# A change to a kernel

A Trainium2 kernel in Tile for eight cores. Each change is traced through the code before it is run; then its result is given, and at the end why.

## The inputs

From the reference program:

~~~python
kernel_name = 'mk_sandwich_d1_jaxref_r8_6a41fa'
~~~

The reference program's inputs, by name, type and shape, before any split over the cores:

~~~text
L0_attn_x: bfloat16 [16, 256, 128]
L0_attn_w_q: bfloat16 [128, 128]
L0_attn_b_q: bfloat16 [128]
L0_attn_w_k: bfloat16 [128, 128]
L0_attn_b_k: bfloat16 [128]
L0_attn_w_v: bfloat16 [128, 128]
L0_attn_b_v: bfloat16 [128]
L0_attn_w_o: bfloat16 [128, 128]
L0_attn_b_o: bfloat16 [128]
L0_ffn_gate_w: bfloat16 [32, 128]
L0_ffn_e_bias: bfloat16 [32]
L0_ffn_up_w: bfloat16 [32, 64, 128]
L0_ffn_down_w: bfloat16 [32, 128, 64]
L0_ffn_shared_up_w: bfloat16 [256, 128]
L0_ffn_shared_down_w: bfloat16 [128, 256]
~~~

## The kernel

This version passes the check below.

~~~python
from concourse import mybir
from concourse.masks import make_identity
AF = mybir.ActivationFunctionType
ALU = mybir.AluOpType
BF = mybir.dt.bfloat16
F32 = mybir.dt.float32
RS8 = 1.0 / (8.0 ** 0.5)
def input_shard_spec():
    return {"L0_attn_x": (("core_a", "core_b", "hbm"), None, None)}
class Emitter:
    def __init__(self, slots):
        self.slots = {k: [0.0] * n for k, n in slots.items()}
        self.nxt = {k: 0 for k in slots}
        self.held = {}
        self.eng = {}
        self.marks = {}
        self.live = []
    def add(self, prio, gen, at=0.0):
        self.live.append([at, prio, gen, None])
        self._advance(self.live[-1])
    def _advance(self, c):
        try:
            c[3] = next(c[2])
        except StopIteration:
            self.live.remove(c)
    def _start(self, c):
        eng, dur, o = c[3]
        t = max(c[0], self.eng.get(eng, 0.0))
        for m in o.get("after", ()):
            if m not in self.marks:
                return None
            t = max(t, self.marks[m])
        for key, pool in o.get("take", ()):
            ring = self.slots[pool]
            v = ring[self.nxt[pool] % len(ring)]
            if v is None:
                return None
            t = max(t, v)
        return t
    def run(self):
        while self.live:
            best = None
            for c in self.live:
                t = self._start(c)
                if t is not None and (best is None or (t, c[1]) < best[0]):
                    best = ((t, c[1]), c)
            (t, _), c = best
            eng, dur, o = c[3]
            for key, pool in o.get("take", ()):
                i = self.nxt[pool] % len(self.slots[pool])
                self.nxt[pool] += 1
                self.slots[pool][i] = None
                self.held[key] = (pool, i)
            end = t + dur
            self.eng[eng] = end
            for key in o.get("give", ()):
                pool, i = self.held.pop(key)
                self.slots[pool][i] = end + 0.1
            for m in o.get("mark", ()):
                self.marks[m] = end + 0.15
            c[0] = t + 0.02 if o.get("go") else end + (0.0 if eng == "-" else 0.15)
            self._advance(c)
def S(eng, dur, **o):
    return (eng, dur, o)
def kernel(tc, ins, outs):
    nc = tc.nc
    out = outs[0]
    with (
        tc.sbuf_pool(name="const", bufs=1) as cp,
        tc.sbuf_pool(name="work", bufs=3) as wp,
        tc.sbuf_pool(name="pts", bufs=4) as pp4,
        tc.psum_pool(name="ps_s", bufs=2) as ps_s,
        tc.psum_pool(name="ps_m", bufs=3) as ps_m,
        tc.psum_pool(name="ps_a", bufs=1) as ps_a,
    ):
        em = Emitter({"mm": 3, "sc": 2, "o": 1, "pt": 4})
        ident = cp.tile([128, 128], BF, name="ident")
        make_identity(nc, ident[:])
        eps = cp.tile([128, 1], F32, name="eps")
        nc.vector.memset(eps[:], 1e-5)
        nc.scalar.preload_act_table_set("natural_log_exp_and_others")
        x = cp.tile([128, 2, 2, 128], BF, name="x")
        nc.sync.dma_start(out=x[:], in_=ins["L0_attn_x"].rearrange("b (p tt) d -> p b tt d", tt=2))
        w4 = [cp.tile([128, 128], BF, name=f"w4_{n}") for n in "qkvo"]
        nc.scalar.dma_start(out=w4[0][:], in_=ins["L0_attn_w_q"][:, :])
        nc.sync.dma_start(out=w4[1][:], in_=ins["L0_attn_w_k"][:, :])
        brow = [cp.tile([1, 128], BF, name=f"br_{n}") for n in "qkvo"]
        nc.scalar.dma_start(out=brow[0][:], in_=ins["L0_attn_b_q"][:].unsqueeze(0))
        nc.sync.dma_start(out=brow[1][:], in_=ins["L0_attn_b_k"][:].unsqueeze(0))
        nc.sync.dma_start(out=w4[2][:], in_=ins["L0_attn_w_v"][:, :])
        nc.sync.dma_start(out=w4[3][:], in_=ins["L0_attn_w_o"][:, :])
        gate_n = cp.tile([32, 128], BF, name="gate_n")
        nc.gpsimd.dma_start(out=brow[2][:], in_=ins["L0_attn_b_v"][:].unsqueeze(0))
        nc.gpsimd.dma_start(out=brow[3][:], in_=ins["L0_attn_b_o"][:].unsqueeze(0))
        nc.gpsimd.dma_start(out=gate_n[:], in_=ins["L0_ffn_gate_w"][:, :])
        dz = cp.tile([128, 512], BF, name="dz")
        nc.vector.memset(dz[:], 0.0)
        onesrow = cp.tile([1, 128], BF, name="onesrow")
        nc.vector.memset(onesrow[:], 1.0)
        mhalf = cp.tile([128, 1], F32, name="mhalf")
        nc.vector.memset(mhalf[:], -0.5)
        WqA = cp.tile([128, 4, 32], BF, name="WqA")
        WqB = cp.tile([128, 4, 32], BF, name="WqB")
        WkA = cp.tile([128, 3, 4, 32], BF, name="WkA")
        WkB = cp.tile([128, 4, 32], BF, name="WkB")
        WvT = cp.tile([128, 128], BF, name="WvT")
        WoT = cp.tile([128, 128], BF, name="WoT")
        for t in (WqA, WqB, WkA, WkB):
            nc.vector.memset(t[:], 0.0)
        brp = cp.tile([1, 6, 4, 32], BF, name="brp")
        nc.vector.memset(brp[:], 0.0)
        for j in range(3):
            nc.vector.memset(brp[:, 2 + j, :, 24 + j:25 + j], 1.0)
        nc.vector.memset(brp[:, 5, :, 8:9], 1.0)
        Va = cp.tile([128, 4, 16, 9], BF, name="Va")
        nc.vector.memset(Va[:, :, :, 8:9], 1.0)
        nc.gpsimd.tensor_copy(out=brp[:, 0, :, 0:24], in_=brow[0][:, 0:96].rearrange("o (g y) -> o g y", g=4))
        nc.gpsimd.tensor_copy(out=brp[:, 1, :, 0:8], in_=brow[0][:, 96:128].rearrange("o (g y) -> o g y", g=4))
        for j in range(3):
            nc.gpsimd.tensor_copy(
                out=brp[:, 2 + j, :, 8 * j:8 * j + 8],
                in_=brow[1][:, 0:96].rearrange("o (g j y) -> o g j y", g=4, j=3)[:, :, j, :])
        nc.gpsimd.tensor_copy(out=brp[:, 5, :, 0:8], in_=brow[1][:, 96:128].rearrange("o (g y) -> o g y", g=4))
        ebias = cp.tile([128, 32], BF, name="ebias")
        nc.gpsimd.dma_start(out=ebias[:], in_=ins["L0_ffn_e_bias"][:].partition_broadcast(128))
        sup_n = cp.tile([128, 2, 128], BF, name="sup_n")
        nc.sync.dma_start(out=sup_n[:], in_=ins["L0_ffn_shared_up_w"].rearrange("(c p) d -> p c d", p=128))
        sdn_n = cp.tile([128, 256], BF, name="sdn_n")
        nc.sync.dma_start(out=sdn_n[:], in_=ins["L0_ffn_shared_down_w"][:, :])
        up_n = [cp.tile([128, 8, 128], BF, name=f"up_n{k}") for k in range(2)]
        dn_n = [cp.tile([128, 16, 64], BF, name=f"dn_n{k}") for k in range(2)]
        upv = ins["L0_ffn_up_w"].rearrange("(c two) i d -> (two i) c d", two=2)
        dnv = ins["L0_ffn_down_w"].rearrange("e h i -> h e i")
        for k in range(2):
            nc.sync.dma_start(out=up_n[k][:], in_=upv[:, 8 * k:8 * k + 8, :])
        for k in range(2):
            nc.sync.dma_start(out=dn_n[k][:], in_=dnv[:, 16 * k:16 * k + 16, :])
        upT = [cp.tile([128, 8, 128], BF, name=f"upT{k}") for k in range(2)]
        dnT = [cp.tile([128, 8, 128], BF, name=f"dnT{k}") for k in range(2)]
        supT = cp.tile([128, 2, 128], BF, name="supT")
        sdnT = cp.tile([128, 2, 128], BF, name="sdnT")
        gateT = cp.tile([128, 32], BF, name="gateT")
        xn = [cp.tile([128, 2, 128], BF, name=f"xn{b}") for b in range(2)]
        xnT = [cp.tile([128, 256], BF, name=f"xnT{b}") for b in range(2)]
        QK = [[cp.tile([128, 256], BF, name=f"QK{i}_{b}") for i in range(6)] for b in range(2)]
        bcol = cp.tile([128, 6], F32, name="bcol")
        mine = cp.tile([128, 4, 128], BF, name="mine")
        Wl = (WqA[:], WqB[:], WkA[:, 0], WkA[:, 1], WkA[:, 2], WkB[:])
        def heat(dst, n=512):
            nc.tensor.matmul(out=dst[:, 0:n], lhsT=dz[:, 0:128], rhs=dz[:, 0:n], start=True, stop=True)
        def mm(shape, dt=F32):
            return ps_m.tile(shape, dt, name="mm")
        def stats(src_list, tag, fine=True):
            n = len(src_list)
            mv = wp.tile([128, n, 2], F32, name=f"mv_{tag}")
            for i, s in enumerate(src_list):
                st = wp.tile([128, 6], F32, name=f"st_{tag}")
                yield S("V", 0.2)
                nc.vector.bn_stats(out=st[:], in_=s)
                yield S("V", 0.08)
                nc.vector.bn_aggr(out=mv[:, i, :], in_=st[:])
            return mv
        def rstd_of(var, n, tag, act):
            r = wp.tile([128, n], F32, name=f"rs_{tag}")
            if act:
                l = wp.tile([128, n], F32, name=f"ln_{tag}")
                yield S("A", 0.19)
                nc.scalar.activation(out=l[:], in_=var, func=AF.Ln, bias=eps[:], scale=1.0)
                yield S("A", 0.1)
                nc.scalar.activation(out=r[:], in_=l[:], func=AF.Exp, scale=-0.5)
            else:
                ve = wp.tile([128, n], F32, name=f"ve_{tag}")
                yield S("G", 0.18)
                nc.gpsimd.tensor_scalar_add(ve[:], var, 1e-5)
                yield S("G", 0.5)
                nc.gpsimd.tensor_tensor(out=r[:], in0=ve[:], in1=mhalf[:, 0:n], op=ALU.pow)
            return r
        def front(b):
            mv = yield from stats([x[:, b, i, :] for i in range(2)], f"l1{b}")
            rstd = yield from rstd_of(mv[:, :, 1], 2, f"l1{b}", True)
            for i in range(2):
                yield S("V", 0.22)
                nc.vector.tensor_scalar(out=xn[b][:, i, :], in0=x[:, b, i, :], scalar1=mv[:, i, 0:1],
                                        scalar2=rstd[:, i:i + 1], op0=ALU.subtract, op1=ALU.mult)
            yield S("P", 0.2, take=[(f"xt{b}", "mm")])
            xt = mm([128, 2, 128], BF)
            for i in range(2):
                nc.tensor.transpose(xt[:, i, :], xn[b][:, i, :], ident[:])
            yield S("V", 0.2, give=[f"xt{b}"], mark=[f"xnT{b}"])
            nc.vector.tensor_copy(out=xnT[b][:], in_=xt[:].rearrange("d i p -> d (i p)"))
            for n, (i, e) in enumerate(zip((0, 2, 3, 4, 1, 5), "VAVAVA" if b == 0 else "VVVVVV")):
                yield S("P", 0.2, take=[((b, "pj", i), "mm")], after=["w_q" if i < 2 else "w_k"], go=True)
                pp = mm([128, 256])
                nc.tensor.matmul(out=pp[:], lhsT=Wl[i].rearrange("d g y -> d (g y)"), rhs=xnT[b][:], start=True, stop=True)
                em.add(1 if b == 0 else 3, evac_qk(b, i, e, pp), em.eng["P"] + 0.2)
        def evac_qk(b, i, e, pp):
            yield S(e, 0.38, give=[(b, "pj", i)], after=["bcol"], mark=[f"qk{b}{i}"])
            if e == "V":
                nc.vector.tensor_scalar_add(QK[b][i][:], pp[:], bcol[:, i:i + 1])
            else:
                nc.scalar.activation(out=QK[b][i][:], in_=pp[:], func=AF.Identity, bias=bcol[:, i:i + 1], scale=1.0)
        def vproj(b):
            yield S("P", 0.3, take=[(b, "mm")], after=[f"xnT{b}", "w_v"])
            vp = mm([128, 2, 128])
            for i in range(2):
                nc.tensor.matmul(out=vp[:, i, :], lhsT=onesrow[:], rhs=brow[2][:], start=True, stop=False)
                nc.tensor.matmul(out=vp[:, i, :], lhsT=xnT[b][:, 128 * i:128 * i + 128], rhs=WvT[:], start=False, stop=True)
            yield S("V", 0.33, give=[b], mark=[f"v{b}"])
            nc.vector.tensor_copy(out=Va[:, 2 * b:2 * b + 2, :, 0:8], in_=vp[:].rearrange("p i (h y) -> p i h y", h=16))
        def weights_q():
            yield S("P", 0.1, take=[("wq", "mm")])
            wt = mm([128, 128], BF)
            nc.tensor.transpose(wt[:], w4[0][:], ident[:])
            yield S("A", 0.13)
            nc.scalar.activation(out=WqA[:, :, 0:24], in_=wt[:, 0:96].rearrange("d (g y) -> d g y", g=4), func=AF.Copy)
            yield S("A", 0.08, give=["wq"], mark=["w_q"])
            nc.scalar.activation(out=WqB[:, :, 0:8], in_=wt[:, 96:128].rearrange("d (g y) -> d g y", g=4), func=AF.Copy)
        def weights_k():
            yield S("P", 0.1, take=[("wk", "mm")])
            wt = mm([128, 128], BF)
            nc.tensor.transpose(wt[:], w4[1][:], ident[:])
            for j in range(3):
                yield S("A", 0.08)
                nc.scalar.activation(
                    out=WkA[:, j, :, 8 * j:8 * j + 8],
                    in_=wt[:, 0:96].rearrange("d (g j y) -> d g j y", g=4, j=3)[:, :, j, :], func=AF.Copy)
            yield S("A", 0.08, give=["wk"], mark=["w_k"])
            nc.scalar.activation(out=WkB[:, :, 0:8], in_=wt[:, 96:128].rearrange("d (g y) -> d g y", g=4), func=AF.Copy)
            yield S("P", 0.3, take=[("bc", "o")])
            bc_ps = ps_a.tile([128, 16, 9], F32, name="o")[:, 0, :]
            for i in range(6):
                nc.tensor.matmul(out=bc_ps[:, i:i + 1], lhsT=brp[:, i, :, :].rearrange("o g y -> o (g y)"),
                                 rhs=onesrow[:, 0:1], start=True, stop=True)
            yield S("A", 0.07, give=["bc"], mark=["bcol"])
            nc.scalar.copy(out=bcol[:], in_=bc_ps[:, 0:6])
        def weights_v():
            yield S("P", 0.1, take=[("wv", "mm")])
            wt = mm([128, 128], BF)
            nc.tensor.transpose(wt[:], w4[2][:], ident[:])
            yield S("V", 0.13, give=["wv"], mark=["w_v"])
            nc.vector.tensor_copy(out=WvT[:], in_=wt[:])
        def weights_f():
            yield S("P", 0.6, take=[("wf", "mm")])
            t = mm([128, 6, 128], BF)
            nc.tensor.transpose(t[:, 5, :], w4[3][:], ident[:])
            for c in range(2):
                nc.tensor.transpose(t[:, c, :], sup_n[:, c, :], ident[:])
                nc.tensor.transpose(t[:, 2 + c, :], sdn_n[:, 128 * c:128 * c + 128], ident[:])
            nc.tensor.transpose(t[:, 4, 0:32], gate_n[:], ident[0:32, 0:32])
            yield S("V", 0.13, mark=["w_o"])
            nc.vector.tensor_copy(out=WoT[:], in_=t[:, 5, :])
            yield S("V", 0.08, mark=["w_g"])
            nc.vector.tensor_copy(out=gateT[:], in_=t[:, 4, 0:32])
            yield S("V", 0.2)
            nc.vector.tensor_copy(out=supT[:], in_=t[:, 0:2, :])
            yield S("V", 0.2, give=["wf"], mark=["w_s"])
            nc.vector.tensor_copy(out=sdnT[:], in_=t[:, 2:4, :])
        def weights_b(name, src, dst, k):
            yield S("P", 0.5, take=[((name, k), "mm")])
            t = mm([128, 8, 128], BF)
            for c in range(8):
                nc.tensor.transpose(t[:, c, :], src[k][:, c, :], ident[:])
            yield S("V", 0.6, give=[(name, k)], mark=[f"{name}{k}"])
            nc.vector.tensor_copy(out=dst[k][:], in_=t[:])
        def hidx(r, slot):
            return 3 * r + slot if slot < 3 else 12 + r
        o_tile = {}
        def attention(u):
            b = u // 2
            Qs = (QK[b][0], QK[b][0], QK[b][0], QK[b][1])
            Ks = (QK[b][2], QK[b][3], QK[b][4], QK[b][5])
            for w, (hf, rp) in enumerate(((0, 0), (0, 1), (1, 0), (1, 1))):
                yield S("P", 0.5, take=[((u, "sc", w), "sc")], go=True,
                        after=[f"qk{b}{i}" for i in ((0, 2, 3) if hf == 0 else (1, 4, 5))])
                sp = ps_s.tile([128, 2, 2, 2, 128], F32, name="sc")
                heat(sp[:, 0].rearrange("p a b c -> p (a b c)"))
                for st in range(2):
                    for si in range(2):
                        for ri in range(2):
                            r, slot = 2 * rp + ri, 2 * hf + si
                            nc.tensor.matmul(out=sp[:, ri, si, st, :], lhsT=Ks[slot][32 * r:32 * r + 32, 128 * st:128 * st + 128],
                                             rhs=Qs[slot][32 * r:32 * r + 32, 128 * (u % 2):128 * (u % 2) + 128], start=True, stop=True)
                em.add(1, wave(u, w, hf, rp, sp), em.eng["P"] + 0.15)
        def wave(u, w, hf, rp, sp):
            b = u // 2
            yield S("A", 0.9, take=[((u, "pt", w), "pt")], give=[(u, "sc", w)])
            pt = pp4.tile([128, 2, 2, 2, 128], BF, name="pt")
            nc.scalar.activation(out=pt[:], in_=sp[:], func=AF.Exp, scale=RS8)
            yield S("P", 0.4, take=[((u, "o"), "o")] if w == 0 else [], after=[f"v{b}"] + ([f"av{u}{w - 1}"] if w else []),
                    give=[(u, "pt", w)], mark=[f"av{u}{w}"])
            if w == 0:
                o_tile[u] = ps_a.tile([128, 16, 9], F32, name="o")
            for ri in range(2):
                for si in range(2):
                    h = hidx(2 * rp + ri, 2 * hf + si)
                    for st in range(2):
                        nc.tensor.matmul(out=o_tile[u][:, h, :], lhsT=pt[:, ri, si, st, :], rhs=Va[:, 2 * b + st, h, :],
                                         start=(st == 0), stop=(st == 1))
        def shared(u, hT, box):
            yield S("P", 0.2, take=[((u, "shp"), "mm")], after=["w_s"])
            shp = mm([128, 2, 128])
            for c in range(2):
                nc.tensor.matmul(out=shp[:, c, :], lhsT=supT[:, c, :], rhs=hT[:], start=True, stop=True)
            shr = wp.tile([128, 2, 128], BF, name="shr")
            yield S("A", 0.27, give=[(u, "shp")])
            nc.scalar.activation(out=shr[:], in_=shp[:], func=AF.Relu)
            shH = wp.tile([128, 2, 128], BF, name="shH")
            yield S("G", 0.63)
            nc.gpsimd.tensor_tensor(out=shH[:], in0=shr[:], in1=shr[:], op=ALU.mult)
            yield S("P", 0.2, take=[((u, "fs"), "mm")])
            fs = mm([128, 128])
            for c in range(2):
                nc.tensor.matmul(out=fs[:], lhsT=shH[:, c, :], rhs=sdnT[:, c, :], start=(c == 0), stop=(c == 1))
            fsb = wp.tile([128, 128], F32, name="fsb")
            yield S("A", 0.16, give=[(u, "fs")], mark=[f"fsb{u}"])
            nc.scalar.activation(out=fsb[:], in_=fs[:], func=AF.Copy)
            box["fsb"] = fsb
        def denom(u, sC, box):
            wsel = wp.tile([128, 32], F32, name="wsel")
            ws = wp.tile([128, 1], F32, name="ws")
            yield S("V", 0.1)
            nc.vector.scalar_tensor_tensor(out=wsel[:], in0=sC[:], scalar=1.0, in1=sC[:], op0=ALU.mult, op1=ALU.mult, accum_out=ws[:])
            wse = wp.tile([128, 1], F32, name="wse")
            yield S("V", 0.07)
            nc.vector.tensor_scalar(out=wse[:], in0=ws[:], scalar1=1e-20, scalar2=0.4, op0=ALU.add, op1=ALU.mult)
            rw = wp.tile([128, 1], F32, name="rw")
            yield S("V", 0.07, mark=[f"rw{u}"])
            nc.vector.reciprocal(rw[:], wse[:])
            box["rw"] = rw
        def chain(u):
            act = u >= 2
            box = {}
            rec = wp.tile([128, 16], F32, name="rec")
            yield S("V", 0.17, after=[f"av{u}3"])
            o_ps = o_tile[u]
            nc.vector.reciprocal(rec[:], o_ps[:, :, 8])
            ob = wp.tile([128, 16, 8], BF, name="ob")
            yield S("V", 0.2, give=[(u, "o")])
            nc.vector.tensor_tensor(out=ob[:], in0=o_ps[:, :, 0:8], in1=rec[:].unsqueeze(2).to_broadcast([128, 16, 8]), op=ALU.mult)
            yield S("P", 0.1, take=[((u, "ot"), "mm")])
            ot = mm([128, 128], BF)
            nc.tensor.transpose(ot[:], ob[:].rearrange("p h y -> p (h y)"), ident[:])
            oT = wp.tile([128, 128], BF, name="oT")
            yield S("V", 0.13, give=[(u, "ot")])
            nc.vector.tensor_copy(out=oT[:], in_=ot[:])
            yield S("P", 0.2, take=[((u, "y"), "mm")], after=["w_o"])
            y = mm([128, 128])
            nc.tensor.matmul(out=y[:], lhsT=onesrow[:], rhs=brow[3][:], start=True, stop=False)
            nc.tensor.matmul(out=y[:], lhsT=oT[:], rhs=WoT[:], start=False, stop=True)
            mv2 = yield from stats([y[:]], "l2")
            rs2 = yield from rstd_of(mv2[:, :, 1], 1, "l2", act)
            w = wp.tile([128, 128], F32, name="w")
            yield S("V", 0.26, give=[(u, "y")])
            nc.vector.scalar_tensor_tensor(out=w[:], in0=y[:], scalar=rs2[:], in1=x[:, u // 2, u % 2, :], op0=ALU.mult, op1=ALU.add)
            em.add(6, residual(u, w, mv2, rs2, box), em.eng["V"])
            mv = yield from stats([w[:]], "l3")
            rstd = yield from rstd_of(mv[:, :, 1], 1, "l3", act)
            hb = wp.tile([128, 128], BF, name="hb")
            yield S("V", 0.26)
            nc.vector.tensor_scalar(out=hb[:], in0=w[:], scalar1=mv[:, 0, 0:1], scalar2=rstd[:], op0=ALU.subtract, op1=ALU.mult)
            yield S("P", 0.1, take=[((u, "ht"), "mm")])
            ht = mm([128, 128], BF)
            nc.tensor.transpose(ht[:], hb[:], ident[:])
            hT = wp.tile([128, 128], BF, name="hT")
            yield S("V", 0.13, give=[(u, "ht")])
            nc.vector.tensor_copy(out=hT[:], in_=ht[:])
            yield S("P", 0.1, take=[((u, "lg"), "mm")], after=["w_g"])
            lg = mm([128, 32])
            nc.tensor.matmul(out=lg[:], lhsT=hT[:], rhs=gateT[:], start=True, stop=True)
            ab = wp.tile([128, 32], F32, name="ab")
            yield S("A", 0.08)
            nc.scalar.activation(out=ab[:], in_=lg[:], func=AF.Abs)
            ea = wp.tile([128, 32], F32, name="ea")
            yield S("A", 0.12)
            nc.scalar.activation(out=ea[:], in_=ab[:], func=AF.Exp, scale=-1.0)
            l0 = wp.tile([128, 32], F32, name="l0")
            yield S("A", 0.12)
            nc.scalar.activation(out=l0[:], in_=ea[:], func=AF.Ln, bias=1.0, scale=1.0)
            nl = wp.tile([128, 32], F32, name="nl")
            yield S("V", 0.1, give=[(u, "lg")])
            nc.vector.scalar_tensor_tensor(out=nl[:], in0=lg[:], scalar=0.0, in1=l0[:], op0=ALU.min, op1=ALU.subtract)
            ss = wp.tile([128, 32], F32, name="ss")
            yield S("A", 0.12)
            nc.scalar.activation(out=ss[:], in_=nl[:], func=AF.Exp, scale=0.5)
            em.add(3, shared(u, hT, box), em.eng["A"])
            sg = wp.tile([128, 32], F32, name="sg")
            yield S("V", 0.1)
            nc.vector.tensor_tensor(out=sg[:], in0=ss[:], in1=ss[:], op=ALU.mult)
            sc = wp.tile([128, 8, 4], F32, name="scb")
            yield S("V", 0.1)
            nc.vector.tensor_tensor(out=sc[:].rearrange("p g k -> p (g k)"), in0=sg[:], in1=ebias[:], op=ALU.add)
            mx = wp.tile([128, 8, 2], F32, name="mx")
            yield S("V", 0.09)
            nc.vector.tensor_tensor(out=mx[:], in0=sc[:, :, 0:2], in1=sc[:, :, 2:4], op=ALU.max)
            g3 = wp.tile([128, 8, 3], F32, name="g3")
            yield S("V", 0.09)
            nc.vector.tensor_tensor(out=g3[:, :, 1:3], in0=sc[:, :, 0:2], in1=sc[:, :, 2:4], op=ALU.add)
            yield S("V", 0.08)
            nc.vector.tensor_tensor(out=g3[:, :, 0], in0=mx[:, :, 0], in1=mx[:, :, 1], op=ALU.add)
            gs = wp.tile([128, 8], F32, name="gs")
            yield S("V", 0.1)
            nc.vector.tensor_reduce(out=gs[:], in_=g3[:], axis=mybir.AxisListType.X, op=ALU.max)
            g8 = wp.tile([128, 8], F32, name="g8")
            yield S("V", 0.08)
            nc.vector.max(out=g8[:], in_=gs[:])
            mk = wp.tile([128, 32], F32, name="mk")
            yield S("V", 0.16)
            nc.vector.scalar_tensor_tensor(out=mk[:].rearrange("p (g k) -> p g k", g=8),
                                           in0=gs[:].unsqueeze(2).to_broadcast([128, 8, 4]), scalar=g8[:, 3:4],
                                           in1=sc[:], op0=ALU.is_ge, op1=ALU.mult)
            t8 = wp.tile([128, 8], F32, name="t8")
            yield S("V", 0.1)
            nc.vector.max(out=t8[:], in_=mk[:])
            sC = wp.tile([128, 32], F32, name="sC")
            yield S("V", 0.16)
            nc.vector.scalar_tensor_tensor(out=sC[:], in0=mk[:], scalar=t8[:, 5:6], in1=ss[:], op0=ALU.is_ge, op1=ALU.mult)
            em.add(5, denom(u, sC, box), em.eng["V"] + 0.5)
            HT = [wp.tile([128, 8, 128], BF, name=f"HT{k}") for k in range(2)]
            for k in range(2):
                g = wp.tile([128, 2, 512], BF, name=f"g{k}")
                for j in range(2):
                    yield S("P", 0.3, take=[((u, "hp", k, j), "mm")], after=[f"w_u{k}"], go=True)
                    hp = mm([128, 8, 64])
                    nc.tensor.matmul(out=hp[:].rearrange("p e i -> p (e i)"), lhsT=hT[:],
                                     rhs=upT[k][:, 4 * j:4 * j + 4, :].rearrange("d c i -> d (c i)"), start=True, stop=True)
                    em.add(2, gate(u, k, j, hp, g, sC), em.eng["P"] + 0.15)
                em.add(2, flip(u, k, g, HT[k]), em.eng["P"])
            yield S("-", 0.0, after=[f"HT{u}0", f"HT{u}1", "w_d0", "w_d1"])
            yield S("P", 0.9, take=[((u, "f"), "mm")])
            f = mm([128, 128])
            for c in range(16):
                nc.tensor.matmul(out=f[:], lhsT=HT[c // 8][:, c % 8, :], rhs=dnT[c // 8][:, c % 8, :], start=(c == 0), stop=(c == 15))
            ft = wp.tile([128, 128], F32, name="ft")
            yield S("V", 0.26, give=[(u, "f")], after=[f"fsb{u}", f"rw{u}", f"x1{u}"])
            nc.vector.scalar_tensor_tensor(out=ft[:], in0=f[:], scalar=box["rw"][:], in1=box["fsb"][:], op0=ALU.mult, op1=ALU.add)
            mv = yield from stats([ft[:]], "l4")
            rstd = yield from rstd_of(mv[:, :, 1], 1, "l4", act)
            z = wp.tile([128, 128], F32, name="z4")
            yield S("V", 0.26)
            nc.vector.tensor_scalar(out=z[:], in0=ft[:], scalar1=mv[:, 0, 0:1], scalar2=rstd[:], op0=ALU.subtract, op1=ALU.mult)
            if u < 3:
                yield S("G", 0.4)
                nc.gpsimd.tensor_tensor(out=mine[:, u, :], in0=z[:], in1=box["x1"][:], op=ALU.add)
            else:
                yield S("V", 0.2)
                nc.vector.tensor_tensor(out=mine[:, u, :], in0=z[:], in1=box["x1"][:], op=ALU.add)
        def residual(u, w, mv2, rs2, box):
            sh = wp.tile([128, 1], F32, name="sh")
            yield S("G", 0.15)
            nc.gpsimd.tensor_tensor(out=sh[:], in0=mv2[:, :, 0], in1=rs2[:], op=ALU.mult)
            x1 = wp.tile([128, 128], F32, name="x1")
            yield S("G", 0.3, mark=[f"x1{u}"])
            nc.gpsimd.tensor_scalar(out=x1[:], in0=w[:], scalar1=sh[:], scalar2=None, op0=ALU.subtract)
            box["x1"] = x1
        def gate(u, k, j, hp, g, sC):
            e0 = 16 * k + 8 * j
            yield S("V", 0.6, give=[(u, "hp", k, j)], mark=[f"g{u}{k}{j}"])
            nc.vector.scalar_tensor_tensor(out=g[:, j, :].rearrange("p (e i) -> p e i", e=8), in0=hp[:], scalar=0.0,
                                           in1=sC[:, e0:e0 + 8].unsqueeze(2).to_broadcast([128, 8, 64]),
                                           op0=ALU.max, op1=ALU.mult)
        def flip(u, k, g, HTk):
            yield S("P", 0.5, take=[((u, "T", k), "mm")], after=[f"g{u}{k}0", f"g{u}{k}1"])
            t = mm([128, 8, 128], BF)
            for c in range(8):
                nc.tensor.transpose(t[:, c, :], g[:, c // 4, 128 * (c % 4):128 * (c % 4) + 128], ident[:])
            yield S("A", 0.9, give=[(u, "T", k)], mark=[f"HT{u}{k}"])
            nc.scalar.activation(out=HTk[:], in_=t[:], func=AF.Square)
        def warmup():
            for i in range(2):
                yield S("P", 2.0, take=[(("wu", i), "sc")])
                sp = ps_s.tile([128, 2, 512], F32, name="sc")
                for j in range(5):
                    heat(sp[:, j % 2, :])
                yield S("-", 0.0, give=[("wu", i)])
        em.add(0, warmup(), 0.3)
        em.add(0, front(0), 2.4)
        em.add(1, weights_q(), 2.8)
        em.add(1, weights_k(), 3.0)
        em.add(2, weights_v(), 3.6)
        em.add(2, vproj(0), 4.0)
        em.add(3, front(1), 3.0)
        em.add(4, vproj(1), 8.0)
        em.add(2, weights_f(), 9.5)
        dn_v = [d[:].rearrange("h (c two) i -> h c (two i)", two=2) for d in dn_n]
        for i, (name, src, dst) in enumerate((("w_u", up_n, upT), ("w_d", dn_v, dnT))):
            for k in range(2):
                em.add(2, weights_b(name, src, dst, k), 11.0 + 3.0 * i + 1.5 * k)
        def attn_all():
            for u in range(4):
                yield from attention(u)
        em.add(0, attn_all(), 5.0)
        for u in range(4):
            em.add(2.5 + 0.01 * u, chain(u), 8.0)
        em.run()
        every = cp.tile([128, 8, 512], BF, name="every")
        with tc.collective(replica_groups=[list(range(8))], shared_outs=[every[:]], sems=1) as cc:
            (recv,) = cc.sems
            inc = cc.remote_dma_broadcast_einops(every[:], mine[:].rearrange("p u d -> p (u d)"), remote_sem=recv, repeat="R p f -> S p R f")
            cc.wait_inc(recv, inc, acquire=[every[:]])
        for b in range(2):
            (nc.sync if b else nc.scalar).dma_start(out=out.rearrange("(r b) (p tt) d -> b p r (tt d)", b=2, tt=2)[b],
                                                    in_=every[:, :, 256 * b:256 * b + 256])
~~~

## The check

Each version is built for the chip and then run in the instruction-level simulator with its race detector on. The run must end, and the outputs must be finite and agree with the reference within bounds. A version can fail by a data race, a semaphore race, a deadlock, NaN or inf, wrong values, a read of memory that it has not written, or a refusal by the build. The simulator fills memory that was never written with NaN and refuses most reads of bytes that still belong to an earlier tile. Tile gives a tile its slot at its first write; tiles of one tag take their slots in the order in which the code first writes them, while other ready work may be reordered; a deadlock over slots is found when the kernel is built.

## Change 1, to the kernel above

~~~diff
--- before.py
+++ after.py
@@ -44,6 +44,8 @@
                 t = self._start(c)
                 if t is not None and (best is None or (t, c[1]) < best[0]):
                     best = ((t, c[1]), c)
+            if best is None:
+                raise RuntimeError(f"emission stuck: {[(c[1], c[3]) for c in self.live]} {self.slots} {self.held}")
             (t, _), c = best
             eng, dur, o = c[3]
             for key, pool in o.get("take", ()):
@@ -426,12 +428,12 @@
                     em.add(2, gate(u, k, j, hp, g, sC), em.eng["P"] + 0.15)
                 em.add(2, flip(u, k, g, HT[k]), em.eng["P"])
             yield S("-", 0.0, after=[f"HT{u}0", f"HT{u}1", "w_d0", "w_d1"])
-            yield S("P", 0.9, take=[((u, "f"), "mm")])
+            yield S("P", 0.9, take=[((u, "f"), "mm")], after=[f"fsb{u}", f"rw{u}", f"x1{u}"])
             f = mm([128, 128])
             for c in range(16):
                 nc.tensor.matmul(out=f[:], lhsT=HT[c // 8][:, c % 8, :], rhs=dnT[c // 8][:, c % 8, :], start=(c == 0), stop=(c == 15))
             ft = wp.tile([128, 128], F32, name="ft")
-            yield S("V", 0.26, give=[(u, "f")], after=[f"fsb{u}", f"rw{u}", f"x1{u}"])
+            yield S("V", 0.26, give=[(u, "f")])
             nc.vector.scalar_tensor_tensor(out=ft[:], in0=f[:], scalar=box["rw"][:], in1=box["fsb"][:], op0=ALU.mult, op1=ALU.add)
             mv = yield from stats([ft[:]], "l4")
             rstd = yield from rstd_of(mv[:, :, 1], 1, "l4", act)
@@ -466,13 +468,15 @@
             yield S("A", 0.9, give=[(u, "T", k)], mark=[f"HT{u}{k}"])
             nc.scalar.activation(out=HTk[:], in_=t[:], func=AF.Square)
         def warmup():
-            for i in range(2):
-                yield S("P", 2.0, take=[(("wu", i), "sc")])
-                sp = ps_s.tile([128, 2, 512], F32, name="sc")
-                for j in range(5):
-                    heat(sp[:, j % 2, :])
-                yield S("-", 0.0, give=[("wu", i)])
-        em.add(0, warmup(), 0.3)
+            yield S("P", 3.4, take=[("wu", "sc")])
+            sp = ps_s.tile([128, 2, 512], F32, name="sc")
+            for j in range(8):
+                heat(sp[:, j % 2, :])
+            for j in range(15):
+                yield S("P", 0.21)
+                heat(sp[:, j % 2, :])
+            yield S("-", 0.0, give=["wu"])
+        em.add(9, warmup(), 0.3)
         em.add(0, front(0), 2.4)
         em.add(1, weights_q(), 2.8)
         em.add(1, weights_k(), 3.0)
~~~

### Trace

**Step 1. Hunks in order.**
- Hunk 1: `Emitter.run` gains a `RuntimeError` when no live generator can start. It touches no chip memory.
- Hunk 2: in `chain`, `after=[f"fsb{u}", f"rw{u}", f"x1{u}"]` moves from the `ft` step on V to the `f` step on P. It touches the tag `mm` (3 slots) and the emission order.
- Hunk 3: `warmup` takes one `sc` tile instead of two. It emits 8 heats, then 15 single heats as separate steps, then gives the slot. Its priority goes from 0 to 9. It touches `ps_s`, banks, the tag `sc` and the PE order.

**Step 2. The new raise.** It stands after the `for c in self.live` loop, inside `while self.live`, and before `(t, _), c = best`. The earlier code would have failed there on unpacking `None`. So the line only matters if emission sticks, which steps 3 to 5 examine. The names `c[1]`, `c[3]`, `self.slots` and `self.held` all exist.

**Step 3. Keys and generator order in `warmup`.** The first step has `take=[("wu", "sc")]`, which unpacks as key `"wu"`, pool `"sc"`. `run` sets `held["wu"] = ("sc", 0)`, and `_advance` then emits the tile and eight heats. The last step's `give=["wu"]` pops that key. Other keys are `"wq"`, `"wk"`, `"wv"`, `"wf"`, `"bc"`, `"xt0"`, `"xt1"`, integers and tuples, so nothing collides. The variable `sp` lives in the generator frame across yields.

The loops: for j=0..7, `sp[:, j % 2, :]` alternates halves 0,1,...,1. For j=0..14 it again goes 0,1,...,0, with j=7 at half 1 and j=14 at half 0. Each half is 512 fp32 = 2 KiB, exactly one bank, and each heat writes N=512. Every index is in range, and `start=True` overwrites without needing earlier contents. The operand `dz` is memset before `em.run()`.

**Step 4. Can the longer-held `sc` slot be taken by attention too early?** The ring has two slots. Warm-up takes index 0, so `nxt` is 1. Wave (0,0) takes index 1 and makes `nxt` 2. Wave (0,1) wants index 0, which stays `None` until warm-up gives it. `_start` returns None there, so attention cannot emit its second tile before the last heat. A middle trip, wave (1,0), is the fifth attention tile and uses index 1 again; the last, (3,3), uses index 0. At Tile level the first writes of `sc` are warm-up, then the waves in order, and every warm-up access precedes wave (0,1)'s first write in the code. The slot release therefore depends only on earlier PE instructions.

Could priority 9 starve warm-up for ever? The comparison is on `(t, c[1])`, with priority only a tie break. Its next step needs no mark and no slot, so `_start` always returns a time. When other P work runs out or waits, warm-up is chosen. The other generators are finite, so the give arrives.

**Step 5. Does any `mm` holder now wait on another `mm` take?** The holders one by one:
- `xt`, `vp`, `wt`, `t`, `ot`, `ht`, `shp` and `fs` are freed by a V or A copy that waits for no later slot.
- `pp` waits for `bcol`. That needs `weights_k` and the `o` slot. `weights_k` takes its `mm` slot around 3.8, when P leaves the 3.4 block that began at 0.3. `front(0)` starts at 2.4 and must pass two statistics, Ln, Exp and two normalisations, reaching about 4.6 before `xt`. So `wq`, `wk` and `wv` take slots 0, 1, 2, and `xt` takes slot 0 again after `wq` is given. `pj0` comes after `wk` has its slot; nothing circles.
- `y` waits for statistics and rstd; `lg` waits for three A steps; `hp` waits for V with `sC` already emitted; flip's `t` waits for A.
- `f` previously held a slot while waiting for `fsb`, whose producer `shared` itself takes two `mm` slots. Now `f` takes its slot only once those marks exist.

The marks have producers free of `f`: `residual` uses G, `denom` uses V, and `shared` needs `w_s`, hT and `mm` slots. Hunk 2 thus removes a hold-and-wait and adds none.

**Step 6. Are `box["rw"]` and `box["fsb"]` filled before use?** `ft` reads both after its own step. The mark is set in `run`, and the same iteration's `_advance` emits the reciprocal or copy and assigns the box. `f` cannot start before the marks, and the `ft` step follows `f` in the same generator. `box["x1"]` is used later still. All three exist.

**Step 7. Work tiles with three buffers and four chains.** The new order could put a fourth tile of a tag ahead of a reader from chain 0. Take `fsb`: its fourth write waits for `ft` of chain 0, which waits for `f(0)` and an `mm` slot. If `fs(3)` were emitted before `f(0)`, it would hold one `mm` slot. A cycle over the `mm` slots would need `f(0)` to find the other two held as well. By the model's durations, four attentions take about 4 each. `fs(3)` comes roughly 9 to 10 after chain 3 starts (near 24 or later, with contention), while `f(0)` comes about 16 after chain 0 starts near 12. The margin is several units, and chain 0 also has the lower priority number, which wins ties. `fsb(0)` is normally ready well before both `HT` marks, so the moved marks add little delay.

For `x1`, chain 3's write may come near `mine` of chain 0. It blocks no PSUM slot, since `w` has already released `y`; other ready work may pass it. `HT0` and `HT1` of chain 3 come far after `f(0)`. The exact order cannot be fully tabulated by hand, so a small deadlock risk remains.

**Step 8. Banks and races.** `sc` is 4 KiB, two banks; two slots make 4 banks, plus 3 for `mm` and 1 for `o`: 8, unchanged. An `mm` tile `[128, 8, 128]` BF is 2 KiB. Late heats hit slot 0 while ScalarE reads slot 1, in other banks, so the Trainium skill's bank-collision rule on PSUM is kept. When wave (0,1) reuses slot 0, both writers are TensorE; the skill states that matmuls start and complete in program order. Heat values are never read.

A heat clears `has_written` over its own bank only, as the PSUM page states. The open accumulation groups (`y`, `vp`, `f`, `fs`, `o_tile`) lie in other banks, so interleaved heats do not disturb them.

**Step 9. Weighing.** Arithmetic is untouched, and no new operand is introduced. The riskiest new access is the late heat into `sp` while other PE groups are open; it closes on `give=["wu"]` with the ring check `if v is None`. The residual doubt is a slot cycle from the shifted emission order, which hunk 2 makes less likely. The forecast is a pass.

Verdict before the run: it passes the check (chance of passing: 88 in 100).

### Result

The version deadlocked.

~~~text
concourse.bass_interp.DeadlockException: Deadlock detected!
Tile x1_862 (needed by I-870, InstTensorScalarPtr from kernel.py::455) is waiting for a slot of tag 'x1' (without tag= or offset=, a tile's tag is its name) of pool 'work' (bufs=3); all of that tag's slots are held by x1_753, x1_799, x1_810.
Tile hT_935 (needed by I-946, InstTensorCopy from kernel.py::368) is waiting for a slot of tag 'hT' (without tag= or offset=, a tile's tag is its name) of pool 'work' (bufs=3); all of that tag's slots are held by hT_813, hT_845, hT_865.
If the tiles on a line above must be live at the same time, raise bufs= for their tag or give some of them another tag.
Core 0, ins I-954, InstMatmult from kernel.py::371 deadlocked waiting for instruction I-946, InstTensorCopy from kernel.py::368 to complete in instruction I-954
Core 0, ins I-965, InstActivation from kernel.py::374 deadlocked waiting for instruction I-954, InstMatmult from kernel.py::371 to complete in instruction I-965
Core 0, ins I-971, InstMatmult from kernel.py::426 deadlocked waiting for instruction I-954, InstMatmult from kernel.py::371 to start in instruction I-971
Core 0, ins I-972, InstActivation from kernel.py::377 deadlocked waiting for instruction I-965, InstActivation from kernel.py::374 to complete in instruction I-972
Core 0, ins I-980, InstMatmult from kernel.py::426 deadlocked waiting for instruction I-971, InstMatmult from kernel.py::426 to start in instruction I-980
Core 0, ins I-982, InstActivation from kernel.py::380 deadlocked waiting for instruction I-972, InstActivation from kernel.py::377 to complete in instruction I-982
Core 0, ins I-987, InstTensorScalarPtr from kernel.py::460 deadlocked waiting for instruction I-971, InstMatmult from kernel.py::426 to complete in instruction I-987
Core 0, ins I-987, InstTensorScalarPtr from kernel.py::460 deadlocked waiting for instruction I-954, InstMatmult from kernel.py::371 to start in instruction I-987
[cut]
~~~

## Trying a fix

Step 7 saw the fourth `x1` but let other work pass it. I-870 (line 455, GpSimd) writes chain 3's x1_862 while x1_753, x1_799 and x1_810 are held; each ends at its `mine` addition, and chain 0's is GpSimd work emitted later. Likewise hT_935, for I-946, finds three `hT` held. I-954 (`lg`) waits for I-946, and I-971 (`hp`) queues behind I-954. I-971 precedes chain 3's I-982 (`l0`), so it serves an earlier chain and reads a held `hT`. The list is cut. Likely trigger: `em.add(9, warmup(), 0.3)` with fifteen yielding heats on one `sc` slot, shifting attention; hunk 2 also reorders. The emitter models no `work` slot. Four chains need four slots for every tag written once per chain. Raising the pool covers them all without changing emission.

~~~diff
--- before.py
+++ after.py
@@ -70,5 +70,5 @@
     with (
         tc.sbuf_pool(name="const", bufs=1) as cp,
-        tc.sbuf_pool(name="work", bufs=3) as wp,
+        tc.sbuf_pool(name="work", bufs=4) as wp,
         tc.sbuf_pool(name="pts", bufs=4) as pp4,
         tc.psum_pool(name="ps_s", bufs=2) as ps_s,
~~~

No `work` tag is first written more than four times, so no such tile waits for a slot. The `mm`, `sc`, `o` and `pt` takes are emitted after the matching gives, so remaining slot waits point backwards in the code. One more buffer costs about 13 KiB per partition, mostly `HT` and `g`, and the total stays near 120 KiB of roughly 208. Emission already completed and is unchanged. A race or wrong value hidden by the deadlock is the remaining, small risk. Chance of passing: 94 in 100.

The patched version passed the check.

The run confirms that four `work` buffers clear both waits with hunks 1 to 3 in place; the patch cures the fault and gives up only SBUF, and the patched version was not run on a chip. That chain 0's `mine` addition is "emitted later" than I-870 rests on order that is not printed, and the trigger was not tested alone. "about 13 KiB" is low: the `work` tiles add about 15. "near 120 KiB" is high: the printed tiles come to about 110. "Four chains need four slots" is too strict: four slots are enough in any emission order, but three are enough where the order puts the oldest tile's last reader first, as in the passing kernel.

## Why change 1 failed

Each chain makes one tile of a tag such as `x1` or `hT`, and a fourth tile needs a slot at its first write. `Emitter({"mm": 3, "sc": 2, "o": 1, "pt": 4})` tracks no `work` tag, so the emitter does not hold a fourth chain's write back until the oldest tile's last reader has been emitted. The passing kernel had the same three slots; only its emission order protected it.

On a chip. The build stops while the instructions are being ordered, so no program exists and nothing reaches a chip.

The trace in hindsight. Step 7 went wrong. It raised the right question but worked out only `fsb`, by guessed durations ("The margin is several units"), and dismissed `x1` with "It blocks no PSUM slot". A wait for an SBUF slot can be part of a deadlock just as well. It never checked `hT`, whose last readers are the `hp` and `shared` matmuls.

Step 4 left the warm-up uncounted: 0.3 + 3.4 + 0.15, then 15 steps of 0.21 + 0.15, holds the `sc` slot until at least 9.25 in the model. The ring hands out its slots in turn, so attention can emit at most wave (0,0) until then. The start "near 12" in step 7 was therefore unsupported. If tile numbers follow creation, the fourth `x1` was created before the third `hT`, so the chains had bunched.

Step 5 is false where it says that `ht` is freed by a copy that waits for no later slot: that copy writes `hT`, a `work` tile, and in the run the fourth one waits for a slot. The copies that free `ot`, `shp` and `fs` write `work` tiles too (`oT`, `shr`, `fsb`), so they could wait in the same way. Its 4.6 for `xt` is also low, since the printed durations and gaps give at least 4.89, though nothing there turns on it.

To carry over. When a change shifts the order in which a software emitter issues code, list every tile tag that the emitter does not track and compare its `bufs` with the number of chains that can be open. If there are fewer slots, trace whether the extra tile's first write can be emitted before the oldest tile's last reader, and whether that reader then waits for that write or for work behind it.
